# A change to a kernel

A Trainium2 kernel in Tile for eight cores. Each change is traced through the code before it is run; then its result is given, and at the end why.

## The inputs

From the reference program:

~~~python
kernel_name = 'mk_seq_postln_d1_jaxref_r8_5b0756'
~~~

The reference program's inputs, by name, type and shape, before any split over the cores:

~~~text
L0_attn_x: bfloat16 [32, 256, 128]
L0_attn_W_kv_down: bfloat16 [128, 128]
L0_attn_W_k_up: bfloat16 [128, 128]
L0_attn_W_v_up: bfloat16 [128, 128]
L0_attn_W_q: bfloat16 [128, 128]
L0_attn_W_q_rope: bfloat16 [128, 32]
L0_attn_W_k_rope: bfloat16 [128, 32]
L0_attn_W_o: bfloat16 [128, 128]
L0_ffn_Wg: bfloat16 [128, 8]
L0_ffn_Wu: bfloat16 [8, 128, 256]
L0_ffn_Wd: bfloat16 [8, 256, 128]
L0_ffn_W1: bfloat16 [128, 256]
L0_ffn_W2: bfloat16 [256, 128]
~~~

## The kernel

This version passes the check below.

~~~python
import math
from contextlib import ExitStack
import ml_dtypes
import numpy as np
import concourse.bass as bass
from concourse import mybir
AF = mybir.ActivationFunctionType
ALU = mybir.AluOpType
AX = mybir.AxisListType
BF = mybir.dt.bfloat16
F32 = mybir.dt.float32
I32 = mybir.dt.int32
ET = mybir.EngineType
PSUM = bass.MemoryType.PSUM
NB = 4
T = 256
D = 128
NH = 16
HD = 8
DR = 32
SCALE = 1.0 / math.sqrt(HD + DR)
EPS = 1e-5
def input_shard_spec():
    return {"L0_attn_x": (("core_a", "core_b", "hbm"), None, None)}
def _consts():
    inv = 1.0 / 10000.0 ** (np.arange(0, DR, 2, dtype=np.float32) / DR)
    fr = np.outer(np.arange(T, dtype=np.float32), inv).astype(np.float32)
    cos, sin = np.cos(fr).T, np.sin(fr).T
    tab = np.concatenate([cos, cos, -sin, sin] * 2, axis=0).astype(np.float32)
    p = np.arange(128)
    maskc = np.stack([((p % 64 >= 32) | ((p % 64) // 8 == j)) for j in range(4)], 1).astype(np.float32)
    f32 = np.concatenate([tab, maskc], axis=1)
    sel = np.zeros((128, 2, 128), np.float32)
    for r in range(2):
        for m in range(32):
            for h in range(2):
                sel[64 * h + m, h, 64 * r + 32 + m] = sel[64 * h + 32 + m, h, 64 * r + 32 + m] = 1
    sel = sel.reshape(128, 256)
    return f32, sel.astype(ml_dtypes.bfloat16)
def kernel(tc, ins, outs):
    nc = tc.nc
    out = outs[0]
    x = ins["L0_attn_x"]
    V, A, PE, G, SP = nc.vector, nc.scalar, nc.tensor, nc.gpsimd, nc.sync
    cf_np, sel_np = _consts()
    cf_d = nc.inline_tensor(cf_np, name="cf32")
    sel_d = nc.inline_tensor(sel_np, name="selbf")
    dsc = nc.dram_tensor("cwscratch", [NB, 16, 128], BF)
    with ExitStack() as es:
        sb = es.enter_context(tc.tile_pool(name="sb", bufs=1))
        wk = es.enter_context(tc.tile_pool(name="wk", bufs=2))
        pS = es.enter_context(tc.tile_pool(name="pS", bufs=2, space=PSUM))
        pO = es.enter_context(tc.tile_pool(name="pO", bufs=2, space=PSUM))
        pM = es.enter_context(tc.tile_pool(name="pM", bufs=2, space=PSUM))
        ev = sb.tile([128, NB, 8, 2 * D], BF, name="ev")
        with tc.collective(replica_groups=[list(range(8))], shared_outs=[ev[:]], sems=NB + 1) as cc, tc.manual_schedule():
            _body(nc, tc, ins, out, x, V, A, PE, G, SP, cf_d, sel_d, dsc, sb, wk, pS, pO, pM, ev, cc)
def _body(nc, tc, ins, out, x, V, A, PE, G, SP, cf_d, sel_d, dsc, sb, wk, pS, pO, pM, ev, cc):
    def mtile(name):
        return pM.tile([128, 512], F32, name=name, tag="m")
    def mbf(name):
        return pM.tile([128, 1024], BF, name=name, tag="m")
    xn = sb.tile([128, NB, 2, D], BF, name="xn")
    xs = sb.tile([128, NB, 2, D], BF, name="xs")
    xv = x.rearrange("b (p s) d -> p b s d", s=2)
    xnv = x.rearrange("b (s p) d -> p b s d", s=2)
    idt = sb.tile([128, 128], BF, name="idt")
    sel = sb.tile([128, 256], BF, name="sel")
    avg = sb.tile([128, 128], BF, name="avg")
    cf = sb.tile([128, 260], F32, name="cf")
    wkd = sb.tile([128, 128], BF, name="wkd")
    wkr = sb.tile([128, 160], BF, name="wkr")
    wvu = sb.tile([128, 128], BF, name="wvu")
    wq = sb.tile([128, 128], BF, name="wq")
    wqr = sb.tile([128, 32], BF, name="wqr")
    wo = sb.tile([128, 128], BF, name="wo")
    wgb = sb.tile([128, 8], BF, name="wgb")
    wu = sb.tile([128, 9, 256], BF, name="wu")
    wd = sb.tile([128, 9, 2, 128], BF, name="wd")
    wqE = sb.tile([128, 2, 2, 64], BF, name="wqE")
    wkE = sb.tile([128, 2, 2, 64], BF, name="wkE")
    wt = sb.tile([128, 128], BF, name="wt")
    wv = sb.tile([128, 128], BF, name="wv")
    epsb = sb.tile([128, 1], F32, name="epsb")
    vaug = sb.tile([128, 8, NH, 9], BF, name="vaug")
    pwm = sb.tile([128, 2], F32, name="pwm")
    pwe = sb.tile([128, 16], F32, name="pwe")
    warm = sb.tile([128, 512], BF, name="warm")
    xT = sb.tile([128, NB, T], BF, name="xT")
    kT = sb.tile([128, NB, 2, T], BF, name="kT")
    qm = sb.tile([128, NB, 2, 4, T], BF, name="qm")
    at = sb.tile([128, NB, 2, NH, HD], BF, name="at")
    aT = sb.tile([128, NB, T], BF, name="aT")
    z = sb.tile([128, NB, 2, D], BF, name="z")
    zT = sb.tile([128, NB, T], BF, name="zT")
    cwb = sb.tile([128, NB, 8, 2, 128], BF, name="cwb")
    cwa = sb.tile([128, NB, 8, 2], BF, name="cwa")
    wg4 = sb.tile([128, 4, 8], BF, name="wg4")
    tr = sb.tile([128, NB, T], BF, name="tr")
    rcp = sb.tile([128, NB, 2, NH], F32, name="rcp")
    badi = sb.tile([1, NB], I32, name="badi")
    onec = sb.tile([128, 1], BF, name="onec")
    yo = sb.tile([128, NB, 2, D], BF, name="yo")
    tab, maskc = cf[:, 0:256], cf[:, 256:260]
    idb = idt[:]
    SP.dma_start(out=xn[:, 0], in_=xnv[:, 0])
    A.dma_start(out=wkr[:, 0:128], in_=ins["L0_attn_W_k_up"][:, :])
    G.memset(idt[:], 0.0)
    G.affine_select(idt[:], idt[:], pattern=[[-1, 128]], compare_op=ALU.not_equal, fill=1.0, base=0, channel_multiplier=1)
    V.memset(warm[:], 0.0)
    V.memset(wqE[:], 0.0)
    V.memset(wkE[:], 0.0)
    SP.dma_start(out=wkd[:], in_=ins["L0_attn_W_kv_down"][:, :])
    A.dma_start(out=wkr[:, 128:160], in_=ins["L0_attn_W_k_rope"][:, :])
    G.dma_start(out=wvu[:], in_=ins["L0_attn_W_v_up"][:, :])
    SP.dma_start(out=wq[:], in_=ins["L0_attn_W_q"][:, :])
    A.dma_start(out=wqr[:], in_=ins["L0_attn_W_q_rope"][:, :])
    G.dma_start(out=sel[:], in_=sel_d[:, :])
    SP.dma_start(out=cf[:], in_=cf_d[:, :])
    A.preload_act_table_set("natural_log_exp_and_others")
    SP.dma_start(out=xn[:, 1:4], in_=xnv[:, 1:4])
    SP.dma_start(out=wo[:], in_=ins["L0_attn_W_o"][:, :])
    SP.dma_start(out=wgb[:], in_=ins["L0_ffn_Wg"][:, :])
    SP.dma_start(out=xs[:], in_=xv)
    for b in range(NB):
        G.memset(vaug[:, 2 * b : 2 * b + 2, :, 8:9], 1.0)
    G.memset(onec[:], 1.0)
    G.memset(avg[:], 1.0 / 128)
    G.memset(pwm[:], -0.5)
    G.memset(pwe[:], math.e)
    V.memset(epsb[:], EPS)
    def dummy(n, k=512):
        dmy = mtile("dmy")
        for _ in range(n):
            PE.matmul(dmy[:, 0:k], warm[:, 0:128], warm[:, 0:k], start=True, stop=True)
    dummy(6)
    def xpose(b):
        px = mbf("px")
        for s in range(2):
            PE.transpose(px[:, s * 128 : s * 128 + 128], xn[:, b, s, :], idb)
        V.tensor_copy(xT[:, b, :], px[:, 0:256])
    def gate_setup():
        pt = mbf("pt")
        PE.transpose(pt[:, 0:128], wo[:], idb)
        woT = sb.tile([128, 128], BF, name="woT")
        V.tensor_copy(woT[:], pt[:, 0:128])
        pg = mtile("pg")
        PE.matmul(pg[:, 0:8], avg[:], wgb[:], start=True, stop=True)
        wgc = sb.tile([128, 8], F32, name="wgc")
        V.tensor_tensor(wgc[:], wgb[:], pg[:, 0:8], op=ALU.subtract)
        V.tensor_copy(wg4[:, 0], wgc[:])
        V.tensor_tensor(wg4[:, 1], wgc[:], wg4[:, 0], op=ALU.subtract)
        return woT
    def gate_setup2(woT):
        pw = mtile("pw")
        PE.matmul(pw[:, 0:8], woT[:], wg4[:, 0], start=True, stop=False)
        PE.matmul(pw[:, 0:8], woT[:], wg4[:, 1], start=False, stop=True)
        V.tensor_copy(wg4[:, 2], pw[:, 0:8])
        V.tensor_tensor(wg4[:, 3], pw[:, 0:8], wg4[:, 2], op=ALU.subtract)
    def proj_t(b):
        ptt = mtile("ptt")
        PE.matmul(ptt[:, 0:256], wt[:], xT[:, b, :], start=True, stop=True)
        V.tensor_tensor(tr[:, b], ptt[:, 0:256], tab, op=ALU.mult)
    qts = {}
    def proj_q(b, g):
        pq = mtile("pq")
        if g == 0:
            qts[b] = wk.tile([128, 2, T], BF, name="qT")
        PE.matmul(pq[:, 0:256], wqE[:, g].rearrange("p r c -> p (r c)"), xT[:, b, :], start=True, stop=False)
        PE.matmul(pq[:, 0:256], sel[:, 0:128], tr[:, b], start=False, stop=True)
        V.tensor_copy(qts[b][:, g], pq[:, 0:256])
    def proj_k(b, g):
        pk = mtile("pk")
        PE.matmul(pk[:, 0:256], wkE[:, g].rearrange("p r c -> p (r c)"), xT[:, b, :], start=True, stop=False)
        PE.matmul(pk[:, 0:256], sel[:, 128:256], tr[:, b], start=False, stop=True)
        V.tensor_copy(kT[:, b, g], pk[:, 0:256])
    def qmask(b, js=(0, 1, 2, 3)):
        for j in js:
            V.tensor_scalar(qm[:, b, :, j, :], qts[b][:], maskc[:, j : j + 1], None, op0=ALU.mult)
    def proj_v(b):
        pv = mtile("pv")
        for qt in range(2):
            PE.matmul(pv[:, qt * 128 : qt * 128 + 128], xT[:, b, qt * 128 : qt * 128 + 128], wv[:], start=True, stop=True)
        V.tensor_copy(vaug[:, 2 * b : 2 * b + 2, :, 0:8], pv[:, 0:256].rearrange("p (n h d) -> p n h d", n=2, h=NH))
    STEPS = [(b, g, kt, jp) for b in range(NB) for g in range(2) for (kt, jp) in ((0, 0), (0, 1), (1, 0))]
    prs = {}
    pos = {0: pO.tile([128, 512], F32, name="po", tag="o")}
    started = set()
    def scores(i):
        b, g, kt, jp = STEPS[i]
        s = pS.tile([128, 2, 512], F32, name="s")
        for r in range(2):
            rs = slice(64 * r, 64 * r + 64)
            rhs = qm[rs, b, g, 2 * jp : 2 * jp + 2, :] if kt == 0 else qm[rs, b, g, :, 128:256]
            PE.matmul(s[:, r, :], kT[rs, b, g, kt * 128 : kt * 128 + 128], rhs, start=True, stop=True, tile_position=(64 * r, 0))
        pr = wk.tile([128, 2, 512], BF, name="pr", bufs=6)
        A.activation(pr[:], s[:], AF.Exp, scale=SCALE)
        if kt == 0:
            dv = pr[:].rearrange("p r (j q) -> p (r j) q", q=256)[:, :, 0:128]
        else:
            dv = pr[:].rearrange("p r (j q) -> p (r j) q", q=128)
        n = 4 if kt == 0 else 8
        G.affine_select(dv, dv, pattern=[[0, n], [1, 128]], compare_op=ALU.is_ge, fill=0.0, base=0, channel_multiplier=-1)
        prs[i] = pr
    def pv_mm(i):
        b, g, kt, jp = STEPS[i]
        pr = prs.pop(i)
        first = i % 6 == 0
        if first:
            started.add(b)
        if first and b > 0:
            pos[b] = pO.tile([128, 512], F32, name="po", tag="o")
        po = pos[b][:, 0:288].rearrange("p (a h c) -> p a h c", a=2, h=NH)
        for r in range(2):
            for jj in range(2 if kt == 0 else 4):
                h = 8 * g + 4 * r + (2 * jp + jj if kt == 0 else jj)
                if kt == 0:
                    for qt in (1, 0):
                        c = jj * 256 + qt * 128
                        PE.matmul(po[:, qt, h, :], pr[:, r, c : c + 128], vaug[:, 2 * b, h, :], start=first, stop=(qt == 0), skip_group_check=True)
                        first = False
                else:
                    PE.matmul(po[:, 1, h, :], pr[:, r, jj * 128 : jj * 128 + 128], vaug[:, 2 * b + 1, h, :], start=False, stop=True, skip_group_check=True)
        if i % 6 == 5:
            rc = rcp[:, b].unsqueeze(3)
            V.reciprocal(rc, po[:, :, :, 8:9])
            V.tensor_tensor(at[:, b], po[:, :, :, 0:8], rc.to_broadcast([128, 2, NH, HD]), op=ALU.mult)
    cks = {}
    def check_a(b):
        rv = rcp[:, b].rearrange("p a h -> p (a h)")
        g1 = wk.tile([128, 32], F32, name="g1")
        g2 = wk.tile([128, 32], BF, name="g2")
        V.tensor_scalar(g1[:], rv, 1e-18, None, op0=ALU.is_gt)
        V.scalar_tensor_tensor(g2[:], rv, 1e18, g1[:], op0=ALU.is_lt, op1=ALU.mult)
        cks[b] = g2
    def check_b(b):
        pb = mtile("pb")
        PE.matmul(pb[0:1, 0:32], onec[:], cks[b][:], start=True, stop=True)
        gs = wk.tile([1, 1], F32, name="gs")
        V.tensor_reduce(gs[:], pb[0:1, 0:32], axis=AX.X, op=ALU.min)
        V.tensor_scalar(badi[:, b : b + 1], gs[:], 127.5, None, op0=ALU.is_lt)
    def guard(b):
        bad = nc.values_load(badi[:, b : b + 1], engines=[ET.Pool], min_val=0, max_val=1)
        with tc.If(bad != 0, preferred_fallthrough_block=False):
            G.memset(at[:, b], 0.0)
    def fin1(b):
        pa = mbf("pa")
        for qt in range(2):
            PE.transpose(pa[:, qt * 128 : qt * 128 + 128], at[:, b, qt].rearrange("p h d -> p (h d)"), idb)
        if b < 2:
            V.tensor_copy(aT[:, b], pa[:, 0:256])
        else:
            A.copy(aT[:, b], pa[:, 0:256])
    fst = {}
    nds = {}
    def fin2a(b):
        pw = mtile("pw")
        av = aT[:, b].rearrange("h (p s) -> h s p", s=2)
        xTv = xT[:, b].rearrange("h (p s) -> h s p", s=2)
        for s in range(2):
            PE.matmul(pw[:, s * 128 : s * 128 + 128], av[:, s, :], wo[:], start=True, stop=True)
        for s in range(2):
            lg = pw[:, 256 + s * 8 : 264 + s * 8]
            PE.matmul(lg, xTv[:, s, :], wg4[:, 0], start=True, stop=False)
            PE.matmul(lg, xTv[:, s, :], wg4[:, 1], start=False, stop=False)
            PE.matmul(lg, av[:, s, :], wg4[:, 2], start=False, stop=False)
            PE.matmul(lg, av[:, s, :], wg4[:, 3], start=False, stop=True)
        lg = pw[:, 256:272].rearrange("p (s e) -> p s e", s=2)
        u = wk.tile([128, 2, D], F32, name="u")
        V.tensor_tensor(u[:], pw[:, 0:256].rearrange("p (s d) -> p s d", s=2), xs[:, b], op=ALU.add)
        st = wk.tile([128, 2, 6], F32, name="st")
        mv = wk.tile([128, 2, 2], F32, name="mv")
        for s in range(2):
            V.bn_stats(st[:, s], u[:, s])
        mx = wk.tile([128, 2, 8], F32, name="mx")
        for s in range(2):
            V.max(mx[:, s], lg[:, s])
        for s in range(2):
            V.bn_aggr(mv[:, s], st[:, s])
        dl = wk.tile([128, 2, 8], F32, name="dl")
        mk = wk.tile([128, 2, 8], F32, name="mk")
        if b < 2:
            V.tensor_tensor(dl[:], lg, mx[:, :, 0:1].to_broadcast([128, 2, 8]), op=ALU.subtract)
        else:
            V.tensor_tensor(dl[:], lg, mx[:, :, 0:1].to_broadcast([128, 2, 8]), op=ALU.is_ge)
            nd = wk.tile([128, 2, 1], F32, name="nd")
            V.tensor_tensor(nd[:], mx[:, :, 0:1], mx[:, :, 1:2], op=ALU.subtract)
            nds[b] = nd
        V.tensor_tensor(mk[:], lg, mx[:, :, 1:2].to_broadcast([128, 2, 8]), op=ALU.is_ge)
        fst[b] = [u, mv, dl, mk]
    def fin2b(b):
        u, mv, dl, mk = fst[b]
        rs = wk.tile([128, 2, 1], F32, name="rs")
        if b < 2:
            A.activation(rs[:], mv[:, :, 1:2], AF.Ln, bias=epsb[:])
            A.activation(rs[:], rs[:], AF.Exp, scale=-0.5)
        else:
            V.tensor_scalar(rs[:], mv[:, :, 1:2], EPS, None, op0=ALU.add)
            G.tensor_tensor(rs[:], rs[:], pwm[:].unsqueeze(2), op=ALU.pow)
        fst[b].append(rs)
    def fin2c(b):
        u, mv, dl, mk, rs = fst[b]
        if b < 2:
            V.tensor_tensor(dl[:], dl[:], rs[:].to_broadcast([128, 2, 8]), op=ALU.mult)
        else:
            V.tensor_tensor(nds[b][:], nds[b][:], rs[:], op=ALU.mult)
        for s in range(2):
            V.tensor_scalar(z[:, b, s], u[:, s], mv[:, s, 0:1], rs[:, s, 0:1], op0=ALU.subtract, op1=ALU.mult)
        ex = wk.tile([128, 2, 8], F32, name="ex")
        fst[b].append(ex)
    def fin2d(b):
        u, mv, dl, mk, rs, ex = fst[b]
        if b < 2:
            A.activation(ex[:], dl[:], AF.Exp)
        else:
            nd = nds[b]
            w2 = wk.tile([128, 2, 1], F32, name="w2")
            A.activation(nd[:], nd[:], AF.Tanh, scale=0.5)
            V.tensor_tensor(ex[:], dl[:], nd[:].to_broadcast([128, 2, 8]), op=ALU.mult)
            V.tensor_scalar(w2[:], nd[:], -0.5, 0.5, op0=ALU.mult, op1=ALU.add)
            for s in range(2):
                V.scalar_tensor_tensor(cwa[:, b, :, s], mk[:, s], w2[:, s], ex[:, s], op0=ALU.mult, op1=ALU.add)
            return
        V.tensor_tensor(ex[:], ex[:], mk[:], op=ALU.mult)
        sm = wk.tile([128, 2], F32, name="sm")
        V.reduce_sum(sm[:], ex[:], axis=AX.X)
        V.reciprocal(sm[:], sm[:])
        V.tensor_tensor(cwa[:, b].rearrange("p e s -> p s e"), ex[:], sm[:].unsqueeze(2).to_broadcast([128, 2, 8]), op=ALU.mult)
    def fin3(b):
        pz = mbf("pz")
        for s in range(2):
            PE.transpose(pz[:, s * 128 : s * 128 + 128], z[:, b, s], idb)
        if b < 2:
            V.tensor_copy(zT[:, b], pz[:, 0:256])
        else:
            A.copy(zT[:, b], pz[:, 0:256])
    def fin4(b):
        pc = mbf("pc")
        PE.transpose(pc[0:16, 0:128], cwa[:, b].rearrange("p e s -> p (e s)"), idb)
        cwT = wk.tile([16, 128], BF, name="cwT")
        V.tensor_copy(cwT[:], pc[0:16, 0:128])
        SP.dma_start(out=dsc[b], in_=cwT[:])
        SP.dma_start(out=cwb[:, b].rearrange("q e s p -> q (e s p)"), in_=dsc[b].flatten().unsqueeze(0).to_broadcast([128, 2048]))
    UNITS = [("ex", 0, e) for e in (0, 2, 4)] + [("sh", 0, 0), ("ex", 0, 6)] + [("ex", 1, e) for e in (0, 2, 4, 6)]
    UNITS += [("ex", 2, 0), ("ex", 2, 2), ("ex", 2, 4), ("sh", 1, 0), ("ex", 2, 6)]
    UNITS += [("hf", s, e) for s in range(2) for e in (0, 4)]
    hts = {}
    pys = {}
    def up(i):
        kind, a, e = UNITS[i]
        pu = pS.tile([128, 2, 512], F32, name="s")
        h = wk.tile([128, 2, 512], BF, name="h", bufs=4)
        if kind == "sh":
            for ft in range(2):
                PE.matmul(pu[:, ft, :], wu[:, 8, ft * 128 : ft * 128 + 128], zT[:, 2 * a : 2 * a + 2, :], start=True, stop=True)
        elif kind == "ex":
            for k in range(2):
                for ft in range(2):
                    PE.matmul(pu[:, k, ft * 256 : ft * 256 + 256], wu[:, e + k, ft * 128 : ft * 128 + 128], zT[:, a, :], start=True, stop=True)
        else:
            for k in range(4):
                for ft in range(2):
                    c = (k % 2) * 256 + ft * 128
                    PE.matmul(pu[:, k // 2, c : c + 128], wu[:, e + k, ft * 128 : ft * 128 + 128], zT[:, 3, a * 128 : a * 128 + 128], start=True, stop=True)
        A.activation(h[:], pu[:], AF.Gelu)
        hts[i] = h
    def scale(i):
        kind, a, e = UNITS[i]
        h = hts[i]
        if kind == "sh":
            return
        h2 = wk.tile([128, 2, 512], BF, name="h2", bufs=4)
        if kind == "ex":
            V.tensor_tensor(
                h2[:].rearrange("f k (a t) -> f k a t", a=2),
                h[:].rearrange("f k (a t) -> f k a t", a=2),
                cwb[:, a, e : e + 2].rearrange("f k s p -> f k (s p)").unsqueeze(2).to_broadcast([128, 2, 2, 256]),
                op=ALU.mult,
            )
        else:
            V.tensor_tensor(
                h2[:].rearrange("f k2 (k a t) -> f (k2 k) a t", a=2, k=2),
                h[:].rearrange("f k2 (k a t) -> f (k2 k) a t", a=2, k=2),
                cwb[:, 3, e : e + 4, a, :].unsqueeze(2).to_broadcast([128, 4, 2, 128]),
                op=ALU.mult,
            )
        hts[i] = h2
    def get_py(b):
        if b in pys:
            return False
        pys[b] = pO.tile([128, 512], F32, name="po", tag="o")
        return True
    def down(i):
        kind, a, e = UNITS[i]
        h = hts.pop(i)
        if kind == "sh":
            for b in (2 * a, 2 * a + 1):
                first = get_py(b)
                for ft in range(2):
                    for s in range(2):
                        c = (b % 2) * 256 + s * 128
                        PE.matmul(pys[b][:, s * 128 : s * 128 + 128], h[:, ft, c : c + 128], wd[:, 8, ft, :], start=first, stop=False, skip_group_check=True)
                        first = False
        elif kind == "ex":
            first = get_py(a)
            for k in range(2):
                for ft in range(2):
                    for s in range(2):
                        c = ft * 256 + s * 128
                        PE.matmul(pys[a][:, s * 128 : s * 128 + 128], h[:, k, c : c + 128], wd[:, e + k, ft, :], start=first, stop=(e + k == 7 and ft == 1), skip_group_check=True)
                        first = False
        else:
            for k in range(4):
                for ft in range(2):
                    c = (k % 2) * 256 + ft * 128
                    PE.matmul(pys[3][:, a * 128 : a * 128 + 128], h[:, k // 2, c : c + 128], wd[:, e + k, ft, :], start=False, stop=(e + k == 7 and ft == 1), skip_group_check=True)
    fns = {}
    def finish_a(b, ss, act):
        n = len(ss)
        s0 = ss[0]
        u2 = wk.tile([128, n, D], F32, name=f"u2_{n}")
        st = wk.tile([128, n, 6], F32, name=f"st_{n}")
        mv = wk.tile([128, n, 2], F32, name=f"mv_{n}")
        V.tensor_tensor(u2[:], pys[b][:, s0 * 128 : (s0 + n) * 128].rearrange("p (s d) -> p s d", s=n), z[:, b, s0 : s0 + n], op=ALU.add)
        for s in range(n):
            V.bn_stats(st[:, s], u2[:, s])
        for s in range(n):
            V.bn_aggr(mv[:, s], st[:, s])
        rs = wk.tile([128, n, 1], F32, name=f"rs_{n}")
        if act:
            A.activation(rs[:], mv[:, :, 1:2], AF.Ln, bias=epsb[:])
            A.activation(rs[:], rs[:], AF.Exp, scale=-0.5)
        else:
            V.tensor_scalar(rs[:], mv[:, :, 1:2], EPS, None, op0=ALU.add)
            G.tensor_tensor(rs[:], rs[:], pwm[:, 0:n].unsqueeze(2), op=ALU.pow)
        fns[b, s0] = (u2, mv, rs)
    def finish_b(b, ss, sem):
        n = len(ss)
        s0 = ss[0]
        u2, mv, rs = fns[b, s0]
        for s in range(n):
            V.tensor_scalar(yo[:, b, s0 + s], u2[:, s], mv[:, s, 0:1], rs[:, s, 0:1], op0=ALU.subtract, op1=ALU.mult)
        if n == 2:
            evv = ev[:, b]
        else:
            evv = ev[:, b].rearrange("p r c -> p (r c)")[:, s0 * 1024 : s0 * 1024 + 1024].rearrange("p (r c) -> p r c", r=8)
        inc = cc.remote_dma_broadcast_einops(
            evv, yo[:, b, s0 : s0 + n].rearrange("p s d -> p (s d)"), remote_sem=cc.sems[sem], repeat="R p c -> S p R c"
        )
        ov = out.rearrange("(r b) (p s) d -> p b r s d", b=NB, s=2)[:, b, :, s0 : s0 + n, :]
        def store(split):
            cc.wait_inc(cc.sems[sem], inc, acquire=[evv])
            src = evv.rearrange("p r (s d) -> p r s d", s=n)
            if split:
                SP.dma_start(out=ov[:, 0:4], in_=src[:, 0:4])
                A.dma_start(out=ov[:, 4:8], in_=src[:, 4:8])
            else:
                SP.dma_start(out=ov, in_=src)
        return store
    def keep_warm(n, k=224):
        for _ in range(n):
            b = max(pos)
            PE.matmul(pos[b][:, 288 : 288 + k], warm[:, 0:128], warm[:, 0:k], start=b not in started, stop=True, skip_group_check=True)
    xpose(0)
    ptk = mbf("ptk")
    PE.transpose(ptk[:, 0:128], wkd[:], idb)
    wkdT = sb.tile([128, 128], BF, name="wkdT")
    V.tensor_copy(wkdT[:], ptk[:, 0:128])
    dummy(7, 128)
    V.tensor_copy(wt[:, 0:32], wqr[:])
    V.tensor_copy(wt[:, 32:48], wqr[:, 16:32])
    V.tensor_copy(wt[:, 48:64], wqr[:, 0:16])
    pf = mtile("pf")
    PE.matmul(pf[:, 0:160], wkdT[:], wkr[:], start=True, stop=True)
    V.tensor_copy(wt[:, 64:96], pf[:, 128:160])
    V.tensor_copy(wt[:, 96:112], pf[:, 144:160])
    V.tensor_copy(wt[:, 112:128], pf[:, 128:144])
    A.copy(wkE[:, :, :, 0:32], pf[:, 0:128].rearrange("p (g r c) -> p g r c", g=2, r=2))
    V.tensor_copy(wqE[:, :, :, 0:32], wq[:].rearrange("p (g r c) -> p g r c", g=2, r=2))
    dummy(5, 128)
    proj_t(0)
    pk = pS.tile([128, 2, 512], F32, name="s")
    pq0 = pM.tile([128, 512], F32, name="pq0", tag="m")
    pq1 = pM.tile([128, 512], F32, name="pq1", tag="m")
    pqs = (pq0, pq1)
    for g in range(2):
        PE.matmul(pk[:, g, 0:256], wkE[:, g].rearrange("p r c -> p (r c)"), xT[:, 0, :], start=True, stop=False)
        PE.matmul(pqs[g][:, 0:256], wqE[:, g].rearrange("p r c -> p (r c)"), xT[:, 0, :], start=True, stop=False)
    for g in range(2):
        PE.matmul(pk[:, g, 0:256], sel[:, 128:256], tr[:, 0], start=False, stop=True)
        PE.matmul(pqs[g][:, 0:256], sel[:, 0:128], tr[:, 0], start=False, stop=True)
    A.copy(kT[:, 0, 0, :], pk[:, 0, 0:256])
    for j in range(4):
        V.tensor_scalar(qm[:, 0, 0, j, :], pq0[:, 0:256], maskc[:, j : j + 1], None, op0=ALU.mult)
    A.copy(kT[:, 0, 1, :], pk[:, 1, 0:256])
    keep_warm(5)
    scores(0)
    pfv = pO.tile([128, 512], F32, name="po", tag="o")
    PE.matmul(pfv[:, 0:128], wkdT[:], wvu[:], start=True, stop=True)
    keep_warm(4)
    scores(1)
    V.tensor_copy(wv[:], pfv[:, 0:128])
    qt0 = wk.tile([128, T], BF, name="qt0")
    V.tensor_copy(qt0[:], pq1[:, 0:256])
    for j in range(4):
        V.tensor_scalar(qm[:, 0, 1, j, :], qt0[:], maskc[:, j : j + 1], None, op0=ALU.mult)
    SP.dma_start(out=wu[:, 8, :], in_=ins["L0_ffn_W1"][:, :])
    SP.dma_start(out=wd[:, 8], in_=ins["L0_ffn_W2"].rearrange("(a f) d -> f a d", f=128))
    SP.dma_start(out=wu[:, 0:8, :], in_=ins["L0_ffn_Wu"].rearrange("e d f -> d e f"))
    SP.dma_start(out=wd[:, 0:8], in_=ins["L0_ffn_Wd"].rearrange("e (a f) d -> f e a d", f=128))
    gsx = {}
    def do_g1():
        gsx[0] = gate_setup()
    def do_g2():
        gate_setup2(gsx[0])
    bg = {}
    def add(i, f, *a):
        bg.setdefault(i, []).append((f, a))
    add(0, xpose, 1)
    add(1, proj_t, 1)
    add(1, proj_v, 0)
    add(2, proj_q, 1, 0)
    add(2, proj_q, 1, 1)
    add(3, proj_k, 1, 0)
    add(3, qmask, 1, (0, 1))
    add(4, proj_k, 1, 1)
    add(4, qmask, 1, (2, 3))
    add(5, xpose, 2)
    add(5, proj_v, 1)
    add(5, do_g1)
    add(6, proj_t, 2)
    add(6, do_g2)
    add(7, proj_q, 2, 0)
    add(8, proj_q, 2, 1)
    add(9, proj_k, 2, 0)
    add(10, proj_k, 2, 1)
    add(10, qmask, 2, (0, 1))
    add(10, xpose, 3)
    add(11, proj_t, 3)
    add(11, proj_v, 2)
    add(11, qmask, 2, (2, 3))
    add(12, proj_q, 3, 0)
    add(13, proj_q, 3, 1)
    add(13, qmask, 3, (0, 1))
    add(14, qmask, 3, (2, 3))
    add(15, proj_k, 3, 0)
    add(15, proj_v, 3)
    add(17, proj_k, 3, 1)
    FIN = [(13, 16, 17, 17, 18, 19, 19), (19, 21, 22, 22, 23, 24, 24), (24, 25, 26, 27, 28, 28, 29), (29, 30, 31, 32, 33, 33, 34)]
    for b in range(NB):
        o = 6 * (b + 1)
        add(o + 2, check_a, b)
        add(o + (4 if b < 3 else 3), check_b, b)
        add(o + (5 if b < 3 else 4), guard, b)
        for t, f in zip(FIN[b], (fin1, fin2a, fin2b, fin2c, fin2d, fin3, fin4)):
            add(t, f, b)
    NS = len(STEPS)
    NU = len(UNITS)
    LAG, MLAG = 3, 3
    WARM = [2, 1, 0, 1, 1, 1] + [2, 1, 1, 1, 0, 1] + [1, 0, 2, 0, 0, 1] + [2, 0, 2, 0, 2, 2]
    stores = {}
    def do_send(i, b, ss, sem):
        stores[i + 3] = finish_b(b, ss, sem)
    for i in range(NS + NU + MLAG):
        if i < NS:
            if i > 1:
                scores(i)
        elif i - NS < NU:
            up(i - NS)
            if i - NS == NU - 1:
                A.preload_act_table_set("natural_log_exp_and_others")
        u = i - NS - 1
        if 0 <= u < NU:
            scale(u)
        if i < NS and i % 6 == 2:
            keep_warm(WARM[i])
        if 0 <= i - LAG < NS:
            pv_mm(i - LAG)
        if 1 < i < NS and i % 6 != 2:
            keep_warm(WARM[i])
        for f, a in bg.pop(i, []):
            f(*a)
        u = i - NS - MLAG
        if u >= 0:
            down(u)
            kind, a, e = UNITS[u]
            if kind == "ex" and e == 6:
                finish_a(a, [0, 1], False)
                add(i + 1, do_send, i + 1, a, [0, 1], a)
            if kind == "hf" and e == 4:
                finish_a(3, [a], a == 1)
                if a == 0:
                    add(i + 1, do_send, i + 1, 3, [0], 3)
                else:
                    do_send(i + 1, 3, [1], 4)
        if i in stores:
            stores.pop(i)(False)
    for k in sorted(stores):
        stores[k](k == max(stores))
    assert not bg
~~~

## The check

Each version is built for the chip and then run in the instruction-level simulator with its race detector on. The run must end, and the outputs must be finite and agree with the reference within bounds. A version can fail by a data race, a semaphore race, a deadlock, NaN or inf, wrong values, a read of memory that it has not written, or a refusal by the build. The simulator fills memory that was never written with NaN and refuses most reads of bytes that still belong to an earlier tile. Tile gives a tile its slot at its first write; tiles of one tag take their slots in the order in which the code first writes them, while other ready work may be reordered; a deadlock over slots is found when the kernel is built. The race detector takes semaphore waits and drains, with what follows from them, as order. Queue order serves between TensorE's matmuls and transposes, except in the row-tile case below; on another engine it does not order a compute instruction's write after an earlier compute instruction's read, whatever the distance. It also counts as data races, when nothing orders them, two engines on one PSUM bank and 32-partition quadrant, reads included; two matmuls from different row tiles of one tiling mode into one bank and quadrant; and two Pool instructions in which different Q7 cores both read or both write the same 16 partitions, the cores being counted from each operand's start partition. A wait on an engine's compute instruction covers its earlier compute instructions. Most reads of SBUF or PSUM bytes last written under another tensor's name are refused, padding included.

## Change 1, to the kernel above

~~~diff
--- before.py
+++ after.py
@@ -53,9 +53,9 @@
         pO = es.enter_context(tc.tile_pool(name="pO", bufs=2, space=PSUM))
         pM = es.enter_context(tc.tile_pool(name="pM", bufs=2, space=PSUM))
         ev = sb.tile([128, NB, 8, 2 * D], BF, name="ev")
-        with tc.collective(replica_groups=[list(range(8))], shared_outs=[ev[:]], sems=NB + 1) as cc, tc.manual_schedule():
-            _body(nc, tc, ins, out, x, V, A, PE, G, SP, cf_d, sel_d, dsc, sb, wk, pS, pO, pM, ev, cc)
-def _body(nc, tc, ins, out, x, V, A, PE, G, SP, cf_d, sel_d, dsc, sb, wk, pS, pO, pM, ev, cc):
+        with tc.manual_schedule(), ExitStack() as cs:
+            _body(nc, tc, ins, out, x, V, A, PE, G, SP, cf_d, sel_d, dsc, sb, wk, pS, pO, pM, ev, cs)
+def _body(nc, tc, ins, out, x, V, A, PE, G, SP, cf_d, sel_d, dsc, sb, wk, pS, pO, pM, ev, cs):
     def mtile(name):
         return pM.tile([128, 512], F32, name=name, tag="m")
     def mbf(name):
@@ -118,7 +118,7 @@
     G.dma_start(out=sel[:], in_=sel_d[:, :])
     SP.dma_start(out=cf[:], in_=cf_d[:, :])
     A.preload_act_table_set("natural_log_exp_and_others")
-    SP.dma_start(out=xn[:, 1:4], in_=xnv[:, 1:4])
+    SP.dma_start_transpose(out=xT[:, 1:4].rearrange("d b t -> d (b t)"), in_=x[1:4].rearrange("b t d -> (b t) d"))
     SP.dma_start(out=wo[:], in_=ins["L0_attn_W_o"][:, :])
     SP.dma_start(out=wgb[:], in_=ins["L0_ffn_Wg"][:, :])
     SP.dma_start(out=xs[:], in_=xv)
@@ -181,7 +181,8 @@
         pv = mtile("pv")
         for qt in range(2):
             PE.matmul(pv[:, qt * 128 : qt * 128 + 128], xT[:, b, qt * 128 : qt * 128 + 128], wv[:], start=True, stop=True)
-        V.tensor_copy(vaug[:, 2 * b : 2 * b + 2, :, 0:8], pv[:, 0:256].rearrange("p (n h d) -> p n h d", n=2, h=NH))
+        E = V.tensor_copy if b == 0 else A.copy
+        E(vaug[:, 2 * b : 2 * b + 2, :, 0:8], pv[:, 0:256].rearrange("p (n h d) -> p n h d", n=2, h=NH))
     STEPS = [(b, g, kt, jp) for b in range(NB) for g in range(2) for (kt, jp) in ((0, 0), (0, 1), (1, 0))]
     prs = {}
     pos = {0: pO.tile([128, 512], F32, name="po", tag="o")}
@@ -226,23 +227,23 @@
             V.reciprocal(rc, po[:, :, :, 8:9])
             V.tensor_tensor(at[:, b], po[:, :, :, 0:8], rc.to_broadcast([128, 2, NH, HD]), op=ALU.mult)
     cks = {}
-    def check_a(b):
-        rv = rcp[:, b].rearrange("p a h -> p (a h)")
-        g1 = wk.tile([128, 32], F32, name="g1")
-        g2 = wk.tile([128, 32], BF, name="g2")
+    def check_a(b, n):
+        rv = rcp[:, b : b + n].rearrange("p b a h -> p (b a h)")
+        g1 = wk.tile([128, 32 * n], F32, name=f"g1_{n}")
+        g2 = wk.tile([128, 32 * n], BF, name=f"g2_{n}")
         V.tensor_scalar(g1[:], rv, 1e-18, None, op0=ALU.is_gt)
         V.scalar_tensor_tensor(g2[:], rv, 1e18, g1[:], op0=ALU.is_lt, op1=ALU.mult)
         cks[b] = g2
-    def check_b(b):
+    def check_b(b, n):
         pb = mtile("pb")
-        PE.matmul(pb[0:1, 0:32], onec[:], cks[b][:], start=True, stop=True)
+        PE.matmul(pb[0:1, 0 : 32 * n], onec[:], cks[b][:], start=True, stop=True)
         gs = wk.tile([1, 1], F32, name="gs")
-        V.tensor_reduce(gs[:], pb[0:1, 0:32], axis=AX.X, op=ALU.min)
+        V.tensor_reduce(gs[:], pb[0:1, 0 : 32 * n], axis=AX.X, op=ALU.min)
         V.tensor_scalar(badi[:, b : b + 1], gs[:], 127.5, None, op0=ALU.is_lt)
-    def guard(b):
+    def guard(b, n):
         bad = nc.values_load(badi[:, b : b + 1], engines=[ET.Pool], min_val=0, max_val=1)
         with tc.If(bad != 0, preferred_fallthrough_block=False):
-            G.memset(at[:, b], 0.0)
+            G.memset(at[:, b : b + n], 0.0)
     def fin1(b):
         pa = mbf("pa")
         for qt in range(2):
@@ -279,7 +280,7 @@
             V.bn_aggr(mv[:, s], st[:, s])
         dl = wk.tile([128, 2, 8], F32, name="dl")
         mk = wk.tile([128, 2, 8], F32, name="mk")
-        if b < 2:
+        if b < 1:
             V.tensor_tensor(dl[:], lg, mx[:, :, 0:1].to_broadcast([128, 2, 8]), op=ALU.subtract)
         else:
             V.tensor_tensor(dl[:], lg, mx[:, :, 0:1].to_broadcast([128, 2, 8]), op=ALU.is_ge)
@@ -300,7 +301,7 @@
         fst[b].append(rs)
     def fin2c(b):
         u, mv, dl, mk, rs = fst[b]
-        if b < 2:
+        if b < 1:
             V.tensor_tensor(dl[:], dl[:], rs[:].to_broadcast([128, 2, 8]), op=ALU.mult)
         else:
             V.tensor_tensor(nds[b][:], nds[b][:], rs[:], op=ALU.mult)
@@ -310,7 +311,7 @@
         fst[b].append(ex)
     def fin2d(b):
         u, mv, dl, mk, rs, ex = fst[b]
-        if b < 2:
+        if b < 1:
             A.activation(ex[:], dl[:], AF.Exp)
         else:
             nd = nds[b]
@@ -344,12 +345,13 @@
     UNITS = [("ex", 0, e) for e in (0, 2, 4)] + [("sh", 0, 0), ("ex", 0, 6)] + [("ex", 1, e) for e in (0, 2, 4, 6)]
     UNITS += [("ex", 2, 0), ("ex", 2, 2), ("ex", 2, 4), ("sh", 1, 0), ("ex", 2, 6)]
     UNITS += [("hf", s, e) for s in range(2) for e in (0, 4)]
+    POOL_UNITS = (4, 6, 8, 10)
     hts = {}
     pys = {}
     def up(i):
         kind, a, e = UNITS[i]
         pu = pS.tile([128, 2, 512], F32, name="s")
-        h = wk.tile([128, 2, 512], BF, name="h", bufs=4)
+        h = wk.tile([128, 2, 512], BF, name="h", bufs=6)
         if kind == "sh":
             for ft in range(2):
                 PE.matmul(pu[:, ft, :], wu[:, 8, ft * 128 : ft * 128 + 128], zT[:, 2 * a : 2 * a + 2, :], start=True, stop=True)
@@ -369,9 +371,10 @@
         h = hts[i]
         if kind == "sh":
             return
-        h2 = wk.tile([128, 2, 512], BF, name="h2", bufs=4)
+        h2 = wk.tile([128, 2, 512], BF, name="h2", bufs=6)
         if kind == "ex":
-            V.tensor_tensor(
+            E = G if i in POOL_UNITS else V
+            E.tensor_tensor(
                 h2[:].rearrange("f k (a t) -> f k a t", a=2),
                 h[:].rearrange("f k (a t) -> f k a t", a=2),
                 cwb[:, a, e : e + 2].rearrange("f k s p -> f k (s p)").unsqueeze(2).to_broadcast([128, 2, 2, 256]),
@@ -415,6 +418,7 @@
                     c = (k % 2) * 256 + ft * 128
                     PE.matmul(pys[3][:, a * 128 : a * 128 + 128], h[:, k // 2, c : c + 128], wd[:, e + k, ft, :], start=False, stop=(e + k == 7 and ft == 1), skip_group_check=True)
     fns = {}
+    ccx = []
     def finish_a(b, ss, act):
         n = len(ss)
         s0 = ss[0]
@@ -438,18 +442,19 @@
         n = len(ss)
         s0 = ss[0]
         u2, mv, rs = fns[b, s0]
+        E = G if b < 3 else V
         for s in range(n):
-            V.tensor_scalar(yo[:, b, s0 + s], u2[:, s], mv[:, s, 0:1], rs[:, s, 0:1], op0=ALU.subtract, op1=ALU.mult)
+            E.tensor_scalar(yo[:, b, s0 + s], u2[:, s], mv[:, s, 0:1], rs[:, s, 0:1], op0=ALU.subtract, op1=ALU.mult)
         if n == 2:
             evv = ev[:, b]
         else:
             evv = ev[:, b].rearrange("p r c -> p (r c)")[:, s0 * 1024 : s0 * 1024 + 1024].rearrange("p (r c) -> p r c", r=8)
-        inc = cc.remote_dma_broadcast_einops(
-            evv, yo[:, b, s0 : s0 + n].rearrange("p s d -> p (s d)"), remote_sem=cc.sems[sem], repeat="R p c -> S p R c"
+        inc = ccx[0].remote_dma_broadcast_einops(
+            evv, yo[:, b, s0 : s0 + n].rearrange("p s d -> p (s d)"), remote_sem=ccx[0].sems[sem], repeat="R p c -> S p R c"
         )
         ov = out.rearrange("(r b) (p s) d -> p b r s d", b=NB, s=2)[:, b, :, s0 : s0 + n, :]
         def store(split):
-            cc.wait_inc(cc.sems[sem], inc, acquire=[evv])
+            ccx[0].wait_inc(ccx[0].sems[sem], inc, acquire=[evv])
             src = evv.rearrange("p r (s d) -> p r s d", s=n)
             if split:
                 SP.dma_start(out=ov[:, 0:4], in_=src[:, 0:4])
@@ -509,6 +514,8 @@
     SP.dma_start(out=wu[:, 0:8, :], in_=ins["L0_ffn_Wu"].rearrange("e d f -> d e f"))
     SP.dma_start(out=wd[:, 0:8], in_=ins["L0_ffn_Wd"].rearrange("e (a f) d -> f e a d", f=128))
     gsx = {}
+    def open_cc():
+        ccx.append(cs.enter_context(tc.collective(replica_groups=[list(range(8))], shared_outs=[ev[:]], sems=NB + 1)))
     def do_g1():
         gsx[0] = gate_setup()
     def do_g2():
@@ -516,7 +523,6 @@
     bg = {}
     def add(i, f, *a):
         bg.setdefault(i, []).append((f, a))
-    add(0, xpose, 1)
     add(1, proj_t, 1)
     add(1, proj_v, 0)
     add(2, proj_q, 1, 0)
@@ -525,39 +531,67 @@
     add(3, qmask, 1, (0, 1))
     add(4, proj_k, 1, 1)
     add(4, qmask, 1, (2, 3))
-    add(5, xpose, 2)
     add(5, proj_v, 1)
+    add(5, proj_t, 2)
     add(5, do_g1)
-    add(6, proj_t, 2)
+    add(6, proj_q, 2, 0)
     add(6, do_g2)
-    add(7, proj_q, 2, 0)
-    add(8, proj_q, 2, 1)
+    add(7, proj_q, 2, 1)
     add(9, proj_k, 2, 0)
+    add(9, qmask, 2, (0, 1))
     add(10, proj_k, 2, 1)
-    add(10, qmask, 2, (0, 1))
-    add(10, xpose, 3)
+    add(10, qmask, 2, (2, 3))
+    add(11, proj_v, 2)
     add(11, proj_t, 3)
-    add(11, proj_v, 2)
-    add(11, qmask, 2, (2, 3))
     add(12, proj_q, 3, 0)
     add(13, proj_q, 3, 1)
     add(13, qmask, 3, (0, 1))
-    add(14, qmask, 3, (2, 3))
+    add(14, check_a, 0, 2)
     add(15, proj_k, 3, 0)
-    add(15, proj_v, 3)
-    add(17, proj_k, 3, 1)
-    FIN = [(13, 16, 17, 17, 18, 19, 19), (19, 21, 22, 22, 23, 24, 24), (24, 25, 26, 27, 28, 28, 29), (29, 30, 31, 32, 33, 33, 34)]
-    for b in range(NB):
-        o = 6 * (b + 1)
-        add(o + 2, check_a, b)
-        add(o + (4 if b < 3 else 3), check_b, b)
-        add(o + (5 if b < 3 else 4), guard, b)
-        for t, f in zip(FIN[b], (fin1, fin2a, fin2b, fin2c, fin2d, fin3, fin4)):
-            add(t, f, b)
+    add(15, qmask, 3, (2, 3))
+    add(15, check_b, 0, 2)
+    add(16, guard, 0, 2)
+    add(16, proj_k, 3, 1)
+    add(27, open_cc)
+    add(17, fin1, 0)
+    add(17, proj_v, 3)
+    add(18, fin2a, 0)
+    add(19, fin2b, 0)
+    add(19, fin2c, 0)
+    add(20, check_a, 2, 1)
+    add(20, fin2d, 0)
+    add(21, fin3, 0)
+    add(21, fin4, 0)
+    add(21, check_b, 2, 1)
+    add(21, fin1, 1)
+    add(22, guard, 2, 1)
+    add(22, fin2a, 1)
+    add(23, fin2b, 1)
+    add(23, fin2c, 1)
+    add(23, fin1, 2)
+    add(24, fin2d, 1)
+    add(24, fin2a, 2)
+    add(25, fin3, 1)
+    add(25, fin4, 1)
+    add(25, fin2b, 2)
+    add(26, check_a, 3, 1)
+    add(26, fin2c, 2)
+    add(27, fin2d, 2)
+    add(27, fin3, 2)
+    add(27, check_b, 3, 1)
+    add(28, fin4, 2)
+    add(28, guard, 3, 1)
+    add(29, fin1, 3)
+    add(30, fin2a, 3)
+    add(31, fin2b, 3)
+    add(32, fin2c, 3)
+    add(33, fin2d, 3)
+    add(33, fin3, 3)
+    add(34, fin4, 3)
     NS = len(STEPS)
     NU = len(UNITS)
-    LAG, MLAG = 3, 3
-    WARM = [2, 1, 0, 1, 1, 1] + [2, 1, 1, 1, 0, 1] + [1, 0, 2, 0, 0, 1] + [2, 0, 2, 0, 2, 2]
+    LAG, MLAG = 3, 4
+    WARM = [2, 1, 0, 1, 1, 1] + [1, 1, 2, 1, 1, 1] + [1, 1, 2, 1, 1, 1] + [1, 2, 2, 1, 1, 2]
     stores = {}
     def do_send(i, b, ss, sem):
         stores[i + 3] = finish_b(b, ss, sem)
~~~

### Trace

1. Hunks in order.
- `tc.collective(...)` leaves the outer `with`; `ExitStack() as cs` inside `tc.manual_schedule()` replaces it.
- The load of `xn[:, 1:4]` becomes `SP.dma_start_transpose` into `xT[:, 1:4]`.
- `proj_v` evacuates on ScalarE for b > 0.
- `check_a/check_b/guard` take n batches; tags `g1_n`, `g2_n`.
- `b < 2` becomes `b < 1` in `fin2a`, `fin2c`, `fin2d`.
- `h`, `h2` go to 6 slots; units 4, 6, 8, 10 scale on GpSimd.
- `finish_b` writes `yo` on GpSimd for b < 3; collective calls go through `ccx[0]`.
- `open_cc` runs at i=27; the `bg` schedule, `MLAG` = 4 and `WARM` change.

2. Does every `ccx[0]` use follow `open_cc`? The first send follows unit 4 (`ex`,0,6): `down` at i = 24+4+4 = 32, `finish_a` there, `do_send` at 33. `add(27, open_cc)` runs at 27. The store loop ends `_body` before `cs` closes, so all waits lie inside the collective. Semaphore indices are a=0,1,2, then 3 and 4, within NB+1 = 5, one send each. `ev` is touched only by sends and stores, both after 27. How the collective's entry behaves under `manual_schedule` is not printed; nothing printed contradicts it.

3. Is the DMA transpose legal, and does it produce the same data? The source `x[1:4]` as `(b t) d` is [768, 128]; the destination `d (b t)` is [128, 768]. HWDGE cannot cast and `xn` is bf16 loaded by SP, so x is bf16. The Trainium skill's DMA page requires HWDGE, SBUF destination, a 2-byte dtype, partition dim a multiple of 16 and 32-byte alignment: SP, `xT`, bf16, 768 and a 512-byte offset fit. Column b·256+t of row d is x[b,t,d], what `xpose` gave. `xpose(0)` alone still reads `xn`, and `SP.dma_start(out=xn[:, 0]...)` fills that part.

4. Can the transpose collide with remote writes? The debugging page warns that transposes and remote writes can hang the DMA rings together. There is one transpose, and `proj_t(1..3)` consume its `xT` output by i=11; the local sends start at 33 and depend, through the outputs, on that data. A peer's early write is a question of its waiting for this core's collective entry at 27, which stands far later than the transpose; the collective's signal code is not printed. Only one stream transposes, so the stream-against-stream corruption does not apply.

5. Projections against consumers. b=1: `proj_t` 1, q 2, k 3 and 4, masks 3 and 4; `scores(6)` at 6. b=2: t 5, q 6 and 7, k 9 and 10, masks 9 and 10; `scores(12)` at 12. b=3: t 11, q 12 and 13, k 15 and 16, masks 13 and 15; `scores(18)` at 18. `proj_v` 1, 5, 11, 17 precede `pv_mm` at 3, 9, 15, 21. `qT` has two slots: batch 3 at 12 reuses batch 1's, last read at 4. ScalarE reads `pv` and writes `vaug` columns 0:8; it may read PSUM, and Tile orders the two engines.

6. Is batch 1 of `rcp` written before the joint check? `pv_mm(11)` runs at i=14, before the `bg` list, and does the reciprocal; `check_a(0,2)` follows in the same trip. The flattened view has 64 columns, `pb[0:1, 0:64]` fits a bank, and all-good columns sum to 128 against 127.5. `badi` columns 0, 2 and 3 are written and loaded; column 1 is neither. `guard(0,2)` at 16 precedes `fin1(0)` at 17 and `fin1(1)` at 21. Batch 2: 20, 21, 22, `fin1` 23. Batch 3: 26, 27, 28, `fin1` 29. The memset operand is [128, n, 2, 16, 8], four free dims, contiguous. The SBUF page names a 4-D layout, so the count is not exceeded.

7. Batch 1's gate. `fin2a(1)` now writes `dl` as a one-hot of the maximum and `nd` = max0−max1. `fin2b(1)` still makes `rs` by Ln and Exp; `fin2c(1)` multiplies `nd` by `rs`. With t = tanh(nd/2) the top weight is 0.5+0.5t and the second 0.5−0.5t, the two-way softmax. Every name read in `fin2d` exists: `nds[1]` is set. Ex and cwa have the same shapes as for batches 2 and 3.

8. Do the two-slot `wk` tags cycle? `fin2a` runs at 18, 22, 24, 30. Batch 2 at 24 takes batch 0's `u`, `mv`, `dl`, `mk`, whose last reads are at 19 and 20. Batch 3 at 30 takes batch 1's, last read by `fin2d(1)` at 24. `nd` is taken at 22, 24, 30, the third reusing batch 1's, free after 24. `rs` at 19, 23, 25, 31 is likewise clear. No slot waits on a later instruction.

9. FFN producers. `up(0)` at 24 has `zT[:,0]` from 21; `up(3)`, shared, at 27 needs `zT[:,1]`, from 25; `up(9)` at 33 has batch 2 from 27; `up(12)` at 36 has batch 3 from 33. `scale(0)` at 25 has `cwb[:,0]` from 21, `scale(5)` at 30 from 25, `scale(9)` at 34 from 28, `scale(14)` at 39 from 34.

10. Slots of `h` and `h2` with MLAG 4. `up(9)` at 33 finds a free `h` slot: even the sixth-previous `h`, unit 3 (shared), is released by `down(3)` at 31. An `h2` written by `scale(u)` at 25+u reuses one from unit u−6 or earlier, read by `down` by 22+u. Extra space is 4 × 2 KiB; the large tiles plus these stay near 125 KiB, well under 208 KiB.

11. PSUM. `pys[0]` at 28 follows batch 2's `po`; `pys[1]` at 31 follows `pos[3]`, finished at 26. `pys[2]` at 37 follows `finish_a(0)` at 32; `pys[3]` at 40 follows `finish_a(1)` at 36. `keep_warm` at i%6==2 precedes the closing `pv_mm` and hits the still open bank's columns 288:512; otherwise it follows the opening one, and `started` makes start False. Every `m` tile is evacuated in the function that takes it. No slot cycle appears.

12. GpSimd operands. `h`, `cwb`, `h2`, `u2`, `mv`, `rs`, `yo` are all SBUF and start at partition 0, so each Q7 core keeps its own 16 partitions. The GPSIMD page warns only of reads from partitions another core wrote; `rs` from the `pow` is read by the same core, and Tile orders that read after the write too. In `tensor_scalar` both scalars are fp32. `u2` comes from VectorE and gets Tile's wait.

13. Tail. The loop ends at i=45, and unit 17 has its `down` there. Sends at 33, 37, 42, 44 and 45 put stores at 36, 40, 45, 47 and 49; the last two run after the loop. `add(i+1, ...)` reaches at most 44, so `assert not bg` holds. Every core has the same order, so send precedes wait everywhere.

14. Weighing: no printed line gives a fault. The riskiest new access is the transpose into `xT[:, 1:4]` with remote traffic later; `add(27, open_cc)` and the first send at 33 close it. What remains is the collective opened late inside `manual_schedule`. The forecast is a pass.

Verdict before the run: it passes the check (chance of passing: 79 in 100).

### Result

The version passed the check.

## Why change 1 passed

A near version failed with a data race:

~~~text
   bass_rust.RaceCondition: Serialization hazard on a cycle of cores: each core sends the next a remote DMA, all can be in flight at once, and on each core one crossbar transpose can be in flight together with the DMA that arrives and the one it sends.
   core 0 > core 1: I-111 (complete once core 1's semaphore $255 >= 4); core 1's transpose I-171 (complete once core 1's semaphore $117 >= 16)
   core 1 > core 0: I-111 (complete once core 0's semaphore $255 >= 6); core 0's transpose I-171 (complete once core 0's semaphore $117 >= 16)
~~~

From that version to this one (the hunks that bear on the fault; 3 others are left out):

~~~diff
--- before.py
+++ after.py
@@ -54,7 +54,7 @@
         pM = es.enter_context(tc.tile_pool(name="pM", bufs=2, space=PSUM))
         ev = sb.tile([128, NB, 8, 2 * D], BF, name="ev")
-        with tc.collective(replica_groups=[list(range(8))], shared_outs=[ev[:]], sems=NB + 1) as cc, tc.manual_schedule():
-            _body(nc, tc, ins, out, x, V, A, PE, G, SP, cf_d, sel_d, dsc, sb, wk, pS, pO, pM, ev, cc)
-def _body(nc, tc, ins, out, x, V, A, PE, G, SP, cf_d, sel_d, dsc, sb, wk, pS, pO, pM, ev, cc):
+        with tc.manual_schedule(), ExitStack() as cs:
+            _body(nc, tc, ins, out, x, V, A, PE, G, SP, cf_d, sel_d, dsc, sb, wk, pS, pO, pM, ev, cs)
+def _body(nc, tc, ins, out, x, V, A, PE, G, SP, cf_d, sel_d, dsc, sb, wk, pS, pO, pM, ev, cs):
     def mtile(name):
         return pM.tile([128, 512], F32, name=name, tag="m")
@@ -514,4 +515,6 @@
     SP.dma_start(out=wd[:, 0:8], in_=ins["L0_ffn_Wd"].rearrange("e (a f) d -> f e a d", f=128))
     gsx = {}
+    def open_cc():
+        ccx.append(cs.enter_context(tc.collective(replica_groups=[list(range(8))], shared_outs=[ev[:]], sems=NB + 1)))
     def do_g1():
         gsx[0] = gate_setup()
~~~

The place most likely to break is `SP.dma_start_transpose(out=xT[:, 1:4]...)` in a kernel whose cores later push `yo` to one another with `remote_dma_broadcast_einops`. The rule is in the Trainium skill's page on debugging hangs and in the message: a cycle of cores, each with a crossbar transpose that can be in flight together with the remote write arriving and the one it sends, is a hazard.

With `repeat=` the broadcast is a push, so each send of `yo` is a remote write into its receivers. These sends hang on the core's own `xT` data, so they follow its own transpose. That does not cover what opening the collective sends: where the opening stands ahead of the transpose, such a write can be in flight while its sender and its receiver both transpose.

The near version has the same transpose but opens `tc.collective(...)` around the whole of `_body`, ahead of the transpose. Its run reports core 0 > core 1 and core 1 > core 0, each with I-111 against the other's transpose I-171. I-111 is numbered before the transpose and the sends of `yo` come much later in the code, so it belongs to what the collective's opening issues; the message does not name it further.

This version opens the collective in `open_cc`, placed by `add(27, open_cc)`, after the transpose and its consumers up to `add(11, proj_t, 3)`. The pass shows that the detector then finds no such cycle. The cycle needs, on each core, a transpose that can overlap both the arriving write and the one the core sends, so sends held behind their own core's transpose are enough to break it. The waits that hold the opening's writes back are not printed.

On a chip. No chip run of this version is shown, and a pass in the simulator leaves that open.

The trace in hindsight. The forecast was right. Step 4 decided it: it named transposes against remote writes and the late `add(27, open_cc)`, though it left the collective's signal code as unprinted, so peer ordering rested partly on a guess. Step 2 left the collective's late entry open in the same way.

The counts of steps 9 and 11 hold on a recount. One clause of step 11 is false, without harm: "Every `m` tile is evacuated in the function that takes it" leaves out the `dmy` tile of `dummy`, which nothing reads, so that its slot waits only for its own matmuls.

The result settles the late opening and the peer-order doubt for the detector.

To carry over. When a DMA transpose joins a kernel with remote DMAs, check that on every core the remote writes it sends, those of opening the collective included, are kept apart from its transpose, ordered behind it or complete before it starts, or that on every core those arriving are; the data dependence of the later sends does not cover what the opening sends.
